# A change to a kernel

A Trainium2 kernel in raw Bass. Each change is traced through the code before it is run; then its result is given, and at the end why.

## The inputs

From the reference program:

~~~python
kernel_name = 'mk_adaln_d1_jaxref_r4_b88a9c'
~~~

The reference program's inputs, by name, type and shape:

~~~text
L0_attn_x: float32 [8, 512, 256]
L0_attn_in_proj_w: float32 [1024, 256]
L0_attn_conv_w: float32 [512, 4]
L0_attn_conv_b: float32 [512]
L0_attn_x_proj_w: float32 [48, 512]
L0_attn_dt_proj_w: float32 [512, 16]
L0_attn_dt_proj_b: float32 [512]
L0_attn_A_log: float32 [512, 16]
L0_attn_D: float32 [512]
L0_attn_out_proj_w: float32 [256, 512]
L0_attn_ln1_w: float32 [256]
L0_attn_ln1_b: float32 [256]
L0_attn_ffn_w1: float32 [512, 256]
L0_attn_ffn_b1: float32 [512]
L0_attn_ffn_w2: float32 [256, 512]
L0_attn_ffn_b2: float32 [256]
L0_attn_ln2_w: float32 [256]
L0_attn_ln2_b: float32 [256]
L0_ffn_gate_w: float32 [256, 8]
L0_ffn_gate_b: float32 [8]
L0_ffn_w1: float32 [8, 256, 1024]
L0_ffn_b1: float32 [8, 1024]
L0_ffn_w2: float32 [8, 1024, 256]
L0_ffn_b2: float32 [8, 256]
L0_c: float32 [8, 256]
L0_wmod: float32 [256, 1536]
~~~

## The kernel

This version passes the check below. Parts that the changes do not touch are left out, as marked.

~~~python
import concourse.bass as bass
from concourse import mybir
from contextlib import ExitStack
B, L, DM = 8, 512, 256
DI, DS, DC, DTR = 512, 16, 4, 16
NE, FF = 8, 1024
P = 128
TT = L // P
FT = DM // P
JT = DI // P
UNITS = JT * DS
SLOT = 2
NSLOT = UNITS // SLOT
PAIRS = UNITS // 2
NBX = 3
NHC = 4
# ... lines 17 to 26 stand in the diff
U32 = mybir.dt.uint32
I32 = mybir.dt.int32
ALU = mybir.AluOpType
ACT = mybir.ActivationFunctionType
AX = mybir.AxisListType
def wait(engine, sem, value):
    if isinstance(value, int) and value <= 0:
        return
    engine.wait_ge(sem, value)
def wait_apart(engine, sem, value, long_done):
    if not isinstance(value, int):
        value = engine.to_reg(value)
    engine.wait_ge(long_done, 1)
    wait(engine, sem, value)
class Ordered:
    def __init__(self, engine, sem, n):
        self.engine, self.sem, self.n, self.at = engine, sem, n, 0
# ... lines 44 to 46 left out
    def settle(self, seq):
        wait(self.engine, self.sem, seq * self.n + self.at)
    def settle_apart(self, seq, long_done):
        wait_apart(self.engine, self.sem, seq * self.n + self.at, long_done)
# ... lines 51 to 58 stand in the diff
            return ctx.enter_context(nc.sbuf_tensor(name, shape, dt))
        def sem(name):
            return ctx.enter_context(nc.semaphore(name))
        w_in = sb("w_in", [P, FT, 2 * DI])
# ... lines 63 to 72 left out
        f1_b = sb("f1_b", [P, JT])
        ln1_w = sb("ln1_w", [P, FT])
        ln1_b = sb("ln1_b", [P, FT])
        a_neg = sb("a_neg", [P, JT, DS])
# ... lines 77 to 84 stand in the diff
        h_t = sb("h_t", [P, FT, L])
        h_res = sb("h_res", [P, FT, L])
        xs = sb("xs", [P, 2, JT, L])
        zs = sb("zs", [P, JT, L])
        x_dbl = sb("x_dbl", [DTR + 2 * DS, L])
        soft = sb("soft", [P, L])
# ... lines 91 to 94 left out
        c_bc = sb("c_bc", [P, DS, L])
# ... lines 96 to 102 left out
        x1 = sb("x1", [P, TT, DM])
        h3 = sb("h3", [P, TT, RW])
# ... lines 105 to 127 left out
        cond_t = flat_b[:, 3072:3072 + FT * B].rearrange("p (k b) -> p k b", k=FT)
        mod8 = flat_b[0:B, 3328:3328 + 6 * DM].rearrange("p (k n) -> p k n", k=6)
        row8 = flat_b[0:B, 4864:4864 + 5 * DM].rearrange("p (k n) -> p k n", k=5)
        ln2w8 = flat_b[0:B, 6144:6144 + DM]
        ln2b8 = flat_b[0:B, 6400:6400 + DM]
        mag8 = flat_b[0:B, 6656:6656 + 2 * DM].rearrange("p (k n) -> p k n", k=2)
# ... lines 134 to 141 stand in the diff
        bp = [ctx.enter_context(nc.psum_tensor(f"bp{i}", [P, L], F32)) for i in range(2)]
        loaded = sem("loaded")
        rows_stored = sem("rows_stored")
        inits_stored = sem("inits_stored")
        x_loaded = sem("x_loaded")
        res_loaded = sem("res_loaded")
        bc_stored = sem("bc_stored")
        bc_loaded = [sem(f"bc_loaded{g}") for g in range(4)]
        x1_stored = sem("x1_stored")
# ... lines 151 to 205 left out
        slots_ready = sem("slots_ready")
# ... lines 207 to 211 left out
        pp_own = sem("pp_own")
# ... lines 213 to 215 left out
        def program(engine, prelude, front, gates, back, scan, last_front=None):
# ... lines 217 to 233 left out
        def _(sp):
            def prelude():
                for dst, src in (
# ... lines 237 to 254 left out
                    (gate_b[:, :], t["gate_b"]),
                    (ln2w8, t["ln2_w"].to_broadcast([B, DM])),
                    (ln2b8, t["ln2_b"].to_broadcast([B, DM])),
                    (ident[:, :], t["ident"]),
# ... lines 259 to 277 stand in the diff
            def store_bc(s):
                sp.wait_ge(xdbl_ready, s + 1)
                sp.dma_start(d["bc"], x_dbl[DTR:DTR + 2 * DS, :]).then_inc(bc_stored, 16)
                sp.wait_ge(bc_stored, 16 * (s + 1))
            def load_bc(g):
                def step(s):
                    wait(sp, hc_ready, s * UNITS - (UNITS - (JT - 1) * DS - 4 * (g + 1)))
                    n = slice(4 * g, 4 * g + 4)
                    for dst, at in ((b_bc, 0), (c_bc, DS)):
                        src = d["bc"][at + 4 * g:at + 4 * g + 4, :].unsqueeze(0).to_broadcast([P, 4, L])
                        sp.dma_start(dst[:, n, :], src).then_inc(bc_loaded[g], 16)
                return step
            def load_res(s):
                wait(sp, x1_stored, 16 * s)
                wait(sp, n3_ready, s)
# ... lines 293 to 302 stand in the diff
                    gates={}, back={2: [load_res], 20: [store_x1]}, scan=lambda s, n: None)
            sp.wait_ge(x1_stored, 16 * B)
        @block.gpsimd
        def _(pool):
# ... lines 307 to 314 stand in the diff
                last.then_inc(pool_set, 1)
            def softplus(j):
                def step(s):
                    par = s % 2
                    pool.wait_ge(log_ready, s * JT + j + 1)
                    pool.wait_ge(relu_ready, s * JT + j + 1)
                    wait(pool, exp_done, (s - 1) * UNITS + (j + 1) * DS)
                    nc.gpsimd.tensor_tensor(dt[:, j, :], relu_dt[:, :], soft[:, :], ALU.add).then_inc(dt_ready, 1)
                    pool.wait_ge(dt_ready, s * JT + j + 1)
                    nc.gpsimd.tensor_tensor(u[:, j, :], dt[:, j, :], xs[:, par, j, :], ALU.mult).then_inc(u_ready, 1)
                return step
            def copy_res(s):
                wait(pool, out_full, s)
                wait_apart(pool, h_ready, FT * (s + 1), pool_set)
                nc.gpsimd.tensor_copy(h_res[:, :, :], h_t[:, :, :]).then_inc(res_copied, 1)
            def gate_y(j):
                def step(s):
                    pool.wait_ge(y_read, JT * s + j + 1)
                    pool.wait_ge(z_ready, s + 1)
                    nc.gpsimd.tensor_tensor(yg[:, j, :], yg[:, j, :], zs[:, j, :], ALU.mult).then_inc(y_gated, 1)
                return step
            def row(k):
                return mod_row[:, k, :].unsqueeze(1).to_broadcast([P, TT, DM])
            def residual(s):
                pool.wait_ge(n2_ready, s + 1)
                pool.wait_ge(res_loaded, 32 * (s + 1))
# ... lines 341 to 344 left out
                nc.gpsimd.tensor_tensor(x1[:, :, :], norm[:, :, :], x1[:, :, :], ALU.add).then_inc(x1_ready, 1)
            def modulate(s):
# ... lines 347 to 349 left out
                wait(pool, scattered, 16 * 2 * TT * s)
                nc.gpsimd.tensor_tensor(h3[:, :, 0:DM], norm[:, :, :], row(3), ALU.add).then_inc(h3_ready, 1)
                own.finish()
            def scatter(s):
                wait_apart(pool, slots_ready, s + 1, pool_set)
# ... lines 355 to 359 left out
            def products(s, n):
# ... lines 361 to 366 left out
                wait(pool, scan_done, UNITS * s + back_to)
                nc.gpsimd.tensor_tensor(bx[:, q % NBX, :, :], u[:, j, :].unsqueeze(1).to_broadcast([P, 2, L]),
                                        b_bc[:, st:st + 2, :], ALU.mult).then_inc(bx_ready, 1)
            program(pool, prelude,
                    front={26: [softplus(0)]},
                    gates={2: [softplus(1)], 4: [softplus(2)], 6: [softplus(3)], 8: [copy_res],
# ... lines 373 to 375 left out
            pool.wait_ge(scattered, 16 * 2 * TT * B)
        @block.scalar
        def _(act):
            def prelude():
# ... lines 380 to 385 left out
                nc.scalar.activation(a_neg[:, :, :], a_neg[:, :, :], ACT.Identity, scale=-1.0,
                                     bias=zero_bias[:, 0:1]).then_inc(a_ready, 1)
                act.wait_ge(a_ready, 2)
            def guess(sem_in, n_in, k_in, sem_out, lnv_, rstd_):
                def step(s):
                    act.wait_ge(sem_in, n_in * s + k_in)
                    nc.scalar.activation(rstd_, lnv_, ACT.Ln, bias=zero_bias[:, 0:1]).then_inc(sem_out, 1)
                    act.wait_ge(sem_out, 2 * (n_in * s + k_in) - 1)
                    nc.scalar.activation(rstd_, rstd_, ACT.Exp, scale=-0.5, bias=zero_bias[:, 0:1]).then_inc(sem_out, 1)
                return step
            def hidden(s):
# ... lines 397 to 400 left out
                for f in range(FT):
                    nc.scalar.activation(h_t[:, f, :], fp[f][:, :], ACT.Identity, scale=mod_now[:, 2 + f:3 + f],
                                         bias=mod_now[:, f:f + 1]).then_inc(h_ready, 1)
            def tap(j):
                def step(s):
                    if j == 0:
                        wait(act, u_ready, JT * (s - 1))
                        wait(act, y_read, JT * (s - 1))
                    wait_apart(act, xin_full, JT * s + j + 1, consts_set)
                    nc.scalar.activation(xs[:, s % 2, j, :], fp[j % 2][:, :], ACT.Identity,
                                         scale=conv_w[:, j, DC - 1:DC], bias=conv_b[:, j:j + 1]).then_inc(tap_last, 1)
# ... lines 412 to 421 left out
            def copy_z(j):
                def step(s):
                    act.wait_ge(zin_full, JT * s + j + 1)
                    if j == 0:
                        wait(act, y_gated, JT * s)
                    nc.scalar.activation(zs[:, j, :], fp[(1, 1, 1, 0)[j]][:, :], ACT.Identity,
                                         bias=zero_bias[:, 0:1]).then_inc(z_copied, 1)
                return step
            def copy_xdbl(s):
# ... lines 431 to 433 left out
                nc.scalar.activation(x_dbl[:, :], fp[0][0:DTR + 2 * DS, :], ACT.Identity,
                                     bias=zero_bias[0:DTR + 2 * DS, 0:1]).then_inc(xdbl_ready, 1)
            def softlog(j):
                def step(s):
                    act.wait_ge(dt_full, JT * s + j + 1)
                    wait(act, dt_ready, JT * s + j)
                    nc.scalar.activation(soft[:, :], fp[(1, 0, 0, 0)[j]][:, :], ACT.Abs,
                                         bias=dt_b[:, j:j + 1]).then_inc(abs_taken, 1)
                    act.wait_ge(abs_taken, JT * s + j + 1)
                    nc.scalar.activation(soft[:, :], soft[:, :], ACT.Exp, scale=-1.0,
                                         bias=zero_bias[:, 0:1]).then_inc(a_own, 1)
                    act.wait_ge(a_own, JT * s + j + 1)
                    nc.scalar.activation(soft[:, :], soft[:, :], ACT.Ln, bias=ones[:, 0:1]).then_inc(log_ready, 1)
                return step
            def hidden2(s):
                act.wait_ge(n1t_full, s + 1)
                wait(act, logits_full, s)
                for f in range(FT):
                    nc.scalar.activation(h2_t[:, f, :], bp[f][:, :], ACT.Identity, scale=ln1_w[:, f:f + 1],
                                         bias=ln1_b[:, f:f + 1]).then_inc(h2_ready, 1)
            def copy_f1(j):
                def step(s):
                    act.wait_ge(f1_full, JT * s + j + 1)
                    if j == 0:
                        wait(act, f2_full, s)
                    nc.scalar.activation(f1[:, j, :], bp[j % 2][:, :], ACT.Identity,
                                         bias=f1_b[:, j:j + 1]).then_inc(f1_copied, 1)
                return step
            def copy_h3(s):
                act.wait_ge(h3t_full, s + 1)
                for f in range(FT):
                    nc.scalar.activation(h2_t[:, f, :], bp[f][:, :], ACT.Identity,
                                         bias=zero_bias[:, 0:1]).then_inc(h3t_ready, 1)
# ... lines 467 to 475 left out
            program(act, prelude,
# ... lines 477 to 479 left out
                    gates={1: [softlog(1)], 2: [copy_z(0)], 3: [softlog(2)], 4: [copy_z(1)],
# ... lines 481 to 487 left out
        def _(pe):
# ... lines 489 to 517 left out
            def x_in(j):
                def step(s):
                    pe.wait_ge(h_ready, FT * (s + 1))
                    if j >= 2:
                        pe.wait_ge(conv_done, JT * s + j - 1)
                    in_proj(fp[j % 2][:, :], j * P).then_inc(xin_full, 1)
                return step
            def z_in(j):
                def step(s):
                    if j == 0:
                        pe.wait_ge(relu_ready, JT * s + 1)
                    elif j == 3:
                        pe.wait_ge(relu_ready, JT * s + JT)
                    else:
                        pe.wait_ge(z_copied, JT * s + j)
                    in_proj(fp[(1, 1, 1, 0)[j]][:, :], DI + j * P).then_inc(zin_full, 1)
# ... lines 534 to 540 left out
            def dt_proj(j):
                def step(s):
                    pe.wait_ge(xdbl_ready, s + 1)
                    if j >= 2:
                        pe.wait_ge(relu_ready, JT * s + j)
                    nc.tensor.matmul(fp[(1, 0, 0, 0)[j]][:, :], w_dt[:, j * P:(j + 1) * P], x_dbl[0:DTR, :],
                                     start=True, stop=True).then_inc(dt_full, 1)
# ... lines 548 to 563 left out
            def ffn1(j):
                def step(s):
                    pe.wait_ge(h2_ready, FT * (s + 1))
                    if j >= 2:
                        pe.wait_ge(f1_copied, JT * s + j - 1)
                    for f in range(FT):
                        last = nc.tensor.matmul(bp[j % 2][:, :], w_f1[:, f, j * P:(j + 1) * P], h2_t[:, f, :],
                                                start=(f == 0), stop=(f == FT - 1))
                    last.then_inc(f1_full, 1)
# ... lines 573 to 584 left out
            def turn_h3(s):
                pe.wait_ge(h3_ready, s + 1)
                transposes(h3, bp).then_inc(h3t_full, 1)
            def gate(s):
                pe.wait_ge(h3t_ready, FT * (s + 1))
# ... lines 590 to 596 left out
            def rank(s):
# ... lines 598 to 600 left out
                nc.tensor.matmul(bp[1][:, TT * NE:2 * TT * NE], ones[:, :], m, start=True, stop=True).then_inc(rank_full, 1)
            def state_sum(s, n):
                for k in range(n * SLOT, (n + 1) * SLOT):
                    j, st = divmod(k, DS)
                    if st == 0:
                        wait(pe, y_read, JT * s + j)
# ... lines 607 to 612 left out
            program(pe, prelude_all,
                    front={11: [turn_x], 13: [x_in(0)], 14: [x_in(1)], 16: [x_in(2)], 17: [x_in(3)],
                           22: [x_proj], 24: [dt_proj(0)]},
                    gates={0: [dt_proj(1)], 1: [z_in(0)], 2: [dt_proj(2)], 3: [z_in(1)], 4: [dt_proj(3)],
# ... lines 617 to 621 left out
        def _(dve):
# ... lines 623 to 626 left out
            def link(ins):
                pre[0] += 1
                ins.then_inc(v0_own, 1)
                dve.wait_ge(v0_own, pre[0])
# ... lines 631 to 636 stand in the diff
                for k in range(3):
                    link(nc.vector.tensor_copy(mod8[:, 2 * k:2 * k + 2, :].rearrange("p k n -> p (k n)"), ss[k][0:B, :]))
                nc.vector.tensor_copy(mod_col[:, 0:2, :].rearrange("p k b -> p (k b)"),
                                      ysum[:, 0:2 * B]).then_inc(mod_copied, 1)
                nc.vector.tensor_scalar(mod_col[:, 2:4, :].rearrange("p k b -> p (k b)"), ysum[:, 2 * B:4 * B],
                                        1.0, None, ALU.add).then_inc(mod_copied, 1)
# ... lines 643 to 654 left out
                nc.vector.tensor_copy(row8[:, 4, :], mag8[:, 1, :]).then_inc(rows_ready, 1)
            def row_stats(s, o, src, eps, var_sem, bufs):
# ... lines 657 to 665 left out
                nc.vector.tensor_scalar(lnv_[:, :], mv_[:, :, 1], eps, None, ALU.add).then_inc(var_sem, 1)
            def row_norm(s, o, src, dst, log_sem, log_at, ready, bufs):
# ... lines 668 to 686 left out
            def norm_x(s):
                row_norm(s, own_front, lambda q: xrow[:, q, :], lambda q: xrow[:, q, :],
                         ln0_log, 2 * (s + 1), x_normed, front_bufs)
                wait(dve, h_ready, FT * s)
                nc.vector.tensor_copy(mod_now[:, :], mod_col[:, :, s]).then_inc(mod_copied, 1)
                own_front.finish()
            def conv(j):
                def step(s):
                    dve.wait_ge(tap_last, JT * s + j + 1)
                    for k in range(1, DC):
                        dst = xs[:, s % 2, j, k:L]
                        ins = nc.vector.scalar_tensor_tensor(dst, fp[j % 2][:, 0:L - k], conv_w[:, j, DC - 1 - k:DC - k],
                                                             dst, ALU.mult, ALU.add)
                        if k < DC - 1:
                            ins.then_inc(tap_own, 1)
                            dve.wait_ge(tap_own, (JT * s + j) * (DC - 2) + k)
                        else:
                            ins.then_inc(conv_done, 1)
                return step
            def relu(j):
                def step(s):
                    dve.wait_ge(abs_taken, JT * s + j + 1)
                    wait(dve, dt_ready, JT * s + j)
                    nc.vector.tensor_scalar(relu_dt[:, :], fp[(1, 0, 0, 0)[j]][:, :], dt_b[:, j:j + 1], 0.0,
                                            ALU.add, ALU.max).then_inc(relu_ready, 1)
                return step
            def read_y(j):
                def step(s):
                    dve.wait_ge(y_summed, UNITS * s + (j + 1) * DS)
                    if j == 0:
                        wait(dve, out_full, s)
                    nc.vector.scalar_tensor_tensor(yg[:, j, :], xs[:, s % 2, j, :], d_skip[:, j:j + 1], ysum[:, :],
                                                   ALU.mult, ALU.add).then_inc(y_read, 1)
# ... lines 720 to 725 left out
            def norm1(s):
                wait(dve, h3_ready, s)
                row_norm(s, own, half, lambda q: norm[:, q, :], ln_log, 6 * s + 2, n1_ready, back_bufs)
            def leaky(s):
                dve.wait_ge(f1_copied, JT * (s + 1))
                nc.vector.scalar_tensor_tensor(f1[:, :, :], f1[:, :, :], SLOPE, f1[:, :, :],
                                               ALU.mult, ALU.max).then_inc(f1_ready, 1)
# ... lines 733 to 743 left out
            def top2(s):
# ... lines 745 to 761 left out
                nc.vector.tensor_tensor(picks[:, :, :], pick1[:, :, :], pick2[:, :, :], ALU.add).then_inc(picks_ready, 1)
            def slots(s):
                dve.wait_ge(rank_full, s + 1)
                wait(dve, scattered, 16 * 2 * TT * s)
# ... lines 766 to 770 left out
                for q in range(TT):
                    nc.vector.tensor_tensor(slot_f[:, q, :], slot_f[:, q, :], count[:, :], ALU.add)
                    own.done(nc.vector.tensor_tensor(count[:, :], count[:, :], of_tile[:, q, :], ALU.add))
                    own.settle(s)
                for k, pick in enumerate((pick1, pick2)):
                    own.done(nc.vector.tensor_tensor(prod[:, :, :], slot_f[:, :, :], pick[:, :, :], ALU.mult))
# ... lines 777 to 786 stand in the diff
                if k % 2 == 0:
                    dve.wait_ge(bx_ready, PAIRS * s + k // 2 + 1)
                bank = ss[k % NSS][:, :]
                nc.vector.tensor_tensor_scan(bank, bank, bx[:, (k // 2) % NBX, k % 2, :], 0.0,
                                             ALU.mult, ALU.add).then_inc(scan_done, 1)
            def times_c(k, s):
# ... lines 793 to 795 left out
                wait(dve, y_summed, UNITS * s + k + 1 - NHC)
                nc.vector.tensor_tensor(hc[:, k % NHC, :], ss[k % NSS][:, :], c_bc[:, k % DS, :],
                                        ALU.mult).then_inc(hc_ready, 1)
# ... lines 799 to 805 left out
            program(dve, prelude,
                    front={6: [stats_x], 9: [norm_x], 15: [conv(0)], 16: [conv(1)], 18: [conv(2)], 19: [conv(3)], 25: [relu(0)]},
                    gates={1: [relu(1)], 3: [relu(2)], 5: [relu(3)], 8: [read_y(0)], 16: [read_y(1)], 24: [read_y(2)]},
                    back={0: [read_y(3)], 4: [stats1], 7: [norm1], 14: [leaky], 16: [stats2], 18: [norm2],
# ... lines 810 to 816 stand in the diff
    ctx = ExitStack()
    with ctx:
        def sb(name, shape, dt=F32):
            return ctx.enter_context(nc.sbuf_tensor(name, shape, dt))
        def ps(name):
            return ctx.enter_context(nc.psum_tensor(name, [P, 512], F32))
        def sem(name):
            return ctx.enter_context(nc.semaphore(name))
# ... lines 825 to 830 left out
        one8 = sb("one8", [1, NE])
        origin = sb("origin", [1, NE])
        owned = sb("owned", [1, NTILE, NE])
        under = sb("under", [1, NTILE, NE])
# ... lines 835 to 852 stand in the diff
        consts_in = sem("consts_in")
# ... lines 854 to 943 stand in the diff
                    for m in (2 * c, 2 * c + 1):
# ... lines 945 to 955 stand in the diff
                pe.wait_ge(rows_in[par], 16 * (i + 1))
                wait(pe, rows_t_ready, j - 1)
                for f in range(FT):
                    for k in range(RB):
                        last = nc.tensor.transpose(turn[par][:, f * ROWS + k * P:f * ROWS + (k + 1) * P],
                                                   rows[par][:, k, f * P:(f + 1) * P], ident[:, :])
# ... lines 962 to 968 stand in the diff
                        for f in range(FT):
                            last = nc.tensor.matmul(up[c][:, (m % 2) * ROWS:(m % 2 + 1) * ROWS],
                                                    w1[par][:, f, m * P:(m + 1) * P], rows_t[par][:, f, :],
# ... lines 972 to 978 stand in the diff
                    for m in range(MT):
# ... lines 980 to 998 stand in the diff
            def link(ins):
                n[0] += 1
                ins.then_inc(tab_own, 1)
                dve.wait_ge(tab_own, n[0])
            dve.wait_ge(consts_in, 48)
# ... lines 1004 to 1020 left out
            link(nc.vector.tensor_tensor(under[:, :, :], owned[:, :, :], per_tile(e_iota8[0:1, :]), ALU.mult))
            link(nc.vector.tensor_reduce(tab_f[:, NTILE:2 * NTILE], under[:, :, :], AX.X, ALU.add))
            link(nc.vector.tensor_scalar(row_f[:, 2, :], tile_no[:, :], float(ROWS), -float(IDLE_ROW),
                                         ALU.mult, ALU.add))
            link(nc.vector.tensor_tensor(row_f[:, 2, :], row_f[:, 2, :], row_f[:, 0, :], ALU.mult))
            link(nc.vector.scalar_tensor_tensor(tab_f[:, 0:NTILE], row_f[:, 2, :], float(IDLE_ROW), row_f[:, 1, :],
# ... lines 1027 to 1077 stand in the diff
    import concourse.bacc as bacc
    from concourse.bass_utils import run_bass_kernel_spmd
    a = {k: np.asarray(v) for k, v in inputs.items()}
    m = {k[len("L0_attn_"):]: v for k, v in a.items() if k.startswith("L0_attn_")}
# ... lines 1082 to 1108 left out
~~~

## The check

Each version is built for the chip and then run in the instruction-level simulator with its race detector on. The run must end, and the outputs must be finite and agree with the reference within bounds. A version can fail by a data race, a semaphore race, a deadlock, NaN or inf, wrong values, a read of memory that it has not written, or a refusal by the build. The simulator fills memory that was never written with NaN and refuses most reads of bytes that still belong to an earlier tile.

## Change 1, to the kernel above

~~~diff
--- before.py
+++ after.py
@@ -17,10 +17,9 @@
 NSS = 3
 ROWS = 256
 CAP = B * L + ROWS
-NTILE = 2 * B * L // ROWS + NE
+NTILE = (2 * B * L + NE * (ROWS - 1)) // ROWS
 IDLE_ROW = NE * CAP
-DUMP = B * L
-RW = DM + 1
+RW = DM + 2
 LN_EPS_OUT, LN_EPS_IN = 1e-5, 1e-12
 SLOPE = 0.01
 F32 = mybir.dt.float32
@@ -51,8 +50,9 @@
     def finish(self):
         assert self.at == self.n, (self.at, self.n)
         self.at = 0
-def scan_program(nc, t, d, keep):
-    ident, ones, e_iota8, e_base, count = (keep[k] for k in ("ident", "ones", "e_iota8", "e_base", "count"))
+def scan_program(nc, t, d, out, keep):
+    ident, ones, zero_bias, e_iota8, e_base, count = (
+        keep[k] for k in ("ident", "ones", "zero_bias", "e_iota8", "e_base", "count"))
     ctx = ExitStack()
     with ctx:
         def sb(name, shape, dt=F32):
@@ -77,8 +77,7 @@
         f2_b = sb("f2_b", [1, DM])
         gate_b = sb("gate_b", [1, NE])
         before = sb("before", [P, P])
-        zero_bias = sb("zero_bias", [P, 1])
-        token_no = sb("token_no", [P, TT])
+        token_no = sb("token_no", [P, 2, TT])
         mod_col = sb("mod_col", [P, 4, B])
         mod_now = sb("mod_now", [P, 4])
         xrow = sb("xrow", [P, TT, DM])
@@ -134,8 +133,7 @@
         sgn8 = flat_b[0:B, 7168:7168 + 2 * DM].rearrange("p (k n) -> p k n", k=2)
         flat_c = c_bc[:, :, :].rearrange("p n l -> p (n l)")
         pad_rows = flat_c[:, 0:2 * RW].rearrange("p (k n) -> p k n", k=2)
-        pad_no = flat_c[:, 1024:1025]
-        zeros = flat_c[:, 2048:2048 + DM]
+        pad_no = flat_c[:, 1024:1026]
         ss = [ctx.enter_context(nc.psum_tensor(f"ss{i}", [P, L], F32)) for i in range(NSS)]
         ysum = ctx.enter_context(nc.psum_tensor("ysum", [P, L], F32))
         fp = [ctx.enter_context(nc.psum_tensor(f"fp{i}", [P, L], F32)) for i in range(2)]
@@ -259,19 +257,19 @@
                     (before[:, :], t["before"]),
                     (e_base[:, :], t["e_base"].to_broadcast([P, NE])),
                     (e_iota8[:, :], t["e_iota"].to_broadcast([P, NE])),
-                    (token_no[:, :], t["token_no"]),
+                    (token_no[:, 0, :], t["token_no"]),
                 ):
                     sp.dma_start(dst, src).then_inc(loaded, 16)
                 sp.wait_ge(rows_ready, 1)
-                sp.dma_start(d["mod_rows"], row8).then_inc(rows_stored, 16)
-                sp.wait_ge(rows_stored, 16)
+                sp.dma_start(d["mod_rows"], row8[:, 0:4, :]).then_inc(rows_stored, 16)
+                sp.dma_start(d["gate_rows"][0:B, :], row8[:, 4, :]).then_inc(rows_stored, 16)
                 sp.wait_ge(pool_set, 1)
-                zsrc = zeros.unsqueeze(1).to_broadcast([P, (DUMP + P) // P, DM])
-                sp.dma_start(d["acc"].rearrange("(k p) n -> p k n", p=P), zsrc).then_inc(inits_stored, 16)
+                sp.dma_start(d["gate_rows"][B:B + 1, :], pad_rows[0:1, 0, 0:DM]).then_inc(rows_stored, 16)
+                sp.wait_ge(rows_stored, 48)
                 sp.dma_start(d["region"][IDLE_ROW:IDLE_ROW + ROWS, :].rearrange("(k p) n -> p k n", p=P),
                              pad_rows).then_inc(inits_stored, 16)
                 sp.dma_start(d["pads"], pad_rows).then_inc(inits_stored, 16)
-                sp.wait_ge(inits_stored, 48)
+                sp.wait_ge(inits_stored, 32)
             def load_x(s):
                 wait(sp, x_normed, s)
                 sp.dma_start(xrow[:, :, :], t["x"][s, :, :].rearrange("(k p) n -> p k n", p=P)).then_inc(x_loaded, 16)
@@ -293,10 +291,10 @@
                 wait(sp, h3_ready, s)
                 sp.dma_start(x1[:, :, :], t["x"][s, :, :].rearrange("(k p) n -> p k n", p=P)).then_inc(res_loaded, 16)
                 sp.dma_start(mod_row[:, :, :],
-                             d["mod_rows"][bass.ds(s, 1), 0:4, :].to_broadcast([P, 4, DM])).then_inc(res_loaded, 16)
+                             d["mod_rows"][bass.ds(s, 1), :, :].to_broadcast([P, 4, DM])).then_inc(res_loaded, 16)
             def store_x1(s):
                 sp.wait_ge(x1_ready, s + 1)
-                sp.dma_start(d["x1"][s, :, :].rearrange("(k p) n -> p k n", p=P), x1[:, :, :]).then_inc(x1_stored, 16)
+                sp.dma_start(out[s, :, :].rearrange("(k p) n -> p k n", p=P), x1[:, :, :]).then_inc(x1_stored, 16)
             program(sp, prelude,
                     front={0: [load_x], 24: [store_bc], 26: [load_bc(0)], 27: [load_bc(1)],
                            29: [load_bc(2)], 31: [load_bc(3)]},
@@ -307,8 +305,8 @@
             own = Ordered(pool, p_own, 3)
             def prelude():
                 nc.gpsimd.memset(flat_c[:, 0:4096], 0.0).then_inc(pp_own, 1)
-                pool.wait_ge(pp_own, 1)
-                nc.gpsimd.iota(pad_no.bitcast(U32), [[0, 1]], base=DUMP, channel_multiplier=1).then_inc(pp_own, 1)
+                nc.gpsimd.iota(pad_no[:, 0:1].bitcast(U32), [[0, 1]], base=0, channel_multiplier=1)
+                nc.gpsimd.iota(pad_no[:, 1:2].bitcast(U32), [[0, 1]], base=B, channel_multiplier=0).then_inc(pp_own, 1)
                 pool.wait_ge(pp_own, 2)
                 for k in range(2):
                     last = nc.gpsimd.tensor_copy(pad_rows[:, k, DM:RW].bitcast(U32), pad_no.bitcast(U32))
@@ -631,6 +629,7 @@
             def prelude():
                 nc.vector.memset(ones[:, :], 1.0)
                 nc.vector.memset(zero_bias[:, :], 0.0)
+                nc.vector.memset(token_no[:, 1, :], 0.0)
                 nc.vector.memset(count[:, :], 0.0).then_inc(consts_set, 1)
                 dve.wait_ge(loaded, 16 * NW)
                 dve.wait_ge(mod_full, 2)
@@ -777,10 +776,12 @@
                     own.settle(s)
                     own.done(nc.vector.tensor_reduce(slot_s[:, k, :], prod[:, :, :], AX.X, ALU.add))
                     own.settle(s)
-                nc.vector.tensor_copy(h3[:, :, DM].bitcast(U32), token_no[:, :])
+                for k in range(2):
+                    nc.vector.tensor_copy(h3[:, :, DM + k].bitcast(U32), token_no[:, k, :])
                 own.done(nc.vector.tensor_copy(slot_i[:, :, :], slot_s[:, :, :]))
                 own.settle(s)
-                nc.vector.tensor_scalar(token_no[:, :], token_no[:, :], float(L), None, ALU.add).then_inc(slots_ready, 1)
+                nc.vector.tensor_scalar(token_no[:, 0, :], token_no[:, 0, :], float(L), None, ALU.add)
+                nc.vector.tensor_scalar(token_no[:, 1, :], token_no[:, 1, :], 1.0, None, ALU.add).then_inc(slots_ready, 1)
                 own.finish()
             def recur(k, s):
                 dve.wait_ge(exp_done, UNITS * s + k + 1)
@@ -810,7 +811,7 @@
                           21: [stats3], 23: [norm3], 28: [top2], 30: [slots]},
                     scan=scans)
 def expert_program(nc, t, d, out, keep):
-    ident, e_iota8, e_base, count = (keep[k] for k in ("ident", "e_iota8", "e_base", "count"))
+    ident, zero_bias, e_iota8, e_base, count = (keep[k] for k in ("ident", "zero_bias", "e_iota8", "e_base", "count"))
     RB = ROWS // P
     MT = FF // P
     STEPS = B * L // ROWS
@@ -835,18 +836,20 @@
         row_f = sb("row_f", [1, 3, NTILE])
         tab_f = sb("tab_f", [1, 2 * NTILE + NE])
         tab = sb("tab", [1, 2 * NTILE + NE], I32)
-        pads = sb("pads", [P, RB, RW])
+        w1_all = sb("w1_all", [P, NE, FT * FF])
+        w2_all = sb("w2_all", [P, NE, MT * DM])
+        b1_all = sb("b1_all", [P, NE, MT])
+        b2_all = sb("b2_all", [P, NE, DM])
         rows = [sb(f"rows{i}", [P, RB, RW]) for i in range(2)]
         w1 = [sb(f"w1_{i}", [P, FT, FF]) for i in range(2)]
         w2 = [sb(f"w2_{i}", [P, MT, DM]) for i in range(2)]
         b1 = [sb(f"b1_{i}", [P, MT]) for i in range(2)]
-        b2 = [sb(f"b2_{i}", [P, DM]) for i in range(2)]
         rows_t = [sb(f"rows_t{i}", [P, FT, ROWS]) for i in range(2)]
+        tokens = [sb(f"tokens{i}", [P, RB, 2], U32) for i in range(2)]
+        gates = [sb(f"gates{i}", [P, RB, DM]) for i in range(2)]
         hidden = [sb(f"hidden{i}", [P, MT, ROWS]) for i in range(2)]
+        pads = hidden[0][:, :, :].rearrange("p m n -> p (m n)")[:, 0:RB * RW].rearrange("p (k n) -> p k n", k=RB)
         result = [sb(f"result{i}", [P, RB, DM]) for i in range(2)]
-        acc = [sb(f"acc{i}", [P, TT, DM]) for i in range(2)]
-        x1 = [sb(f"x1_{i}", [P, TT, DM]) for i in range(2)]
-        gb = [sb(f"gb{i}", [P, DM]) for i in range(2)]
         up = [ps(f"up{i}") for i in range(4)]
         turn = [ps(f"turn{i}") for i in range(2)]
         down = [ps(f"down{i}") for i in range(2)]
@@ -854,90 +857,98 @@
         tab_own = sem("tab_own")
         tab_ready = sem("tab_ready")
         padded = sem("padded")
+        experts_in = sem("experts_in")
         rows_in = [sem(f"rows_in{i}") for i in range(2)]
-        w1_in = [sem(f"w1_in{i}") for i in range(2)]
-        w2_in = [sem(f"w2_in{i}") for i in range(2)]
+        w1_ready = sem("w1_ready")
+        w2_ready = sem("w2_ready")
         turned = sem("turned")
         rows_t_ready = sem("rows_t_ready")
+        gates_in = [sem(f"gates_in{i}") for i in range(2)]
         up_full = sem("up_full")
         hidden_ready = sem("hidden_ready")
         down_full = sem("down_full")
+        biased = sem("biased")
         result_ready = sem("result_ready")
         added = sem("added")
-        final_in = [sem(f"final_in{i}") for i in range(2)]
-        scaled = sem("scaled")
-        final_ready = sem("final_ready")
-        out_stored = [sem(f"out_stored{i}") for i in range(2)]
         block = ctx.enter_context(nc.Block())
+        PAIRS_OF_TILES = NTILE // 2
+        assert NTILE % 2 == 1
+        def tile_loop(engine, step):
+            step(0, 0, 0)
+            step(1, 1, 0)
+            with engine.Fori(0, PAIRS_OF_TILES - 1) as i:
+                step(2 * i + 2, 0, i + 1)
+                step(2 * i + 3, 1, i + 1)
+            step(NTILE - 1, 0, PAIRS_OF_TILES)
+        def expert_of(engine, j):
+            return engine.value_load(tab[0:1, bass.ds(j + NTILE, 1)], min_val=0, max_val=NE - 1)
         @block.sync
         def _(sp):
             sp.dma_start(steps[:, :], t["steps"]).then_inc(consts_in, 16)
             sp.dma_start(tile_no[:, :], t["tile_no"]).then_inc(consts_in, 16)
-            sp.dma_start(pads[:, :, :], d["pads"]).then_inc(consts_in, 16)
+            sp.dma_start(pads, d["pads"]).then_inc(consts_in, 16)
             sp.wait_ge(consts_in, 48)
             sp.wait_ge(tab_ready, 1)
             for e in range(NE):
                 end = sp.value_load(tab[0:1, 2 * NTILE + e:2 * NTILE + e + 1], min_val=0, max_val=NE * CAP - ROWS)
                 sp.dma_start(d["region"][bass.ds(end, ROWS), :].rearrange("(k p) n -> p k n", p=P),
-                             pads[:, :, :]).then_inc(padded, 16)
+                             pads).then_inc(padded, 16)
             sp.wait_ge(padded, 16 * NE)
-            def load_tile(j, par, i):
+            def load_rows(j, par, i):
                 row = sp.value_load(tab[0:1, bass.ds(j, 1)], min_val=0, max_val=IDLE_ROW)
-                e = sp.value_load(tab[0:1, bass.ds(j + NTILE, 1)], min_val=0, max_val=NE - 1)
-                wait(sp, added, 32 * (j - 1))
+                wait(sp, rows_t_ready, j - 1)
                 sp.dma_start(rows[par][:, :, :],
                              d["region"][bass.ds(row, ROWS), :].rearrange("(k p) n -> p k n", p=P)).then_inc(rows_in[par], 16)
-                sp.dma_start(w1[par][:, :, :],
-                             t["w1"][e, :, :].rearrange("(k p) n -> p k n", p=P)).then_inc(w1_in[par], 16)
-                sp.dma_start(b1[par][:, :], t["b1"][e, :, :]).then_inc(w1_in[par], 16)
-                sp.dma_start(w2[par][:, :, :],
-                             t["w2"][e, :, :].rearrange("(k p) n -> p k n", p=P)).then_inc(w2_in[par], 16)
-                sp.dma_start(b2[par][:, :], t["b2"][bass.ds(e, 1), :].to_broadcast([P, DM])).then_inc(w2_in[par], 16)
-            load_tile(0, 0, 0)
-            load_tile(1, 1, 0)
-            with sp.Fori(0, NTILE // 2 - 1) as i:
-                load_tile(2 * i + 2, 0, i + 1)
-                load_tile(2 * i + 3, 1, i + 1)
-            sp.wait_ge(added, 32 * NTILE)
-            def load_final(s, par):
-                wait(sp, out_stored[par], 16 * (s // 2))
-                sp.dma_start(acc[par][:, :, :],
-                             d["acc3"][s, :, :].rearrange("(k p) n -> p k n", p=P)).then_inc(final_in[par], 16)
-                sp.dma_start(x1[par][:, :, :],
-                             d["x1"][s, :, :].rearrange("(k p) n -> p k n", p=P)).then_inc(final_in[par], 16)
-                sp.dma_start(gb[par][:, :],
-                             d["mod_rows"][s, 4:5, :].to_broadcast([P, DM])).then_inc(final_in[par], 16)
-            for s in range(B):
-                load_final(s, s % 2)
-                if s:
-                    sp.wait_ge(final_ready, s)
-                    sp.dma_start(out[s - 1, :, :].rearrange("(k p) n -> p k n", p=P),
-                                 acc[(s - 1) % 2][:, :, :]).then_inc(out_stored[(s - 1) % 2], 16)
-            sp.wait_ge(final_ready, B)
-            sp.dma_start(out[B - 1, :, :].rearrange("(k p) n -> p k n", p=P),
-                         acc[(B - 1) % 2][:, :, :]).then_inc(out_stored[(B - 1) % 2], 16)
-            for par in range(2):
-                sp.wait_ge(out_stored[par], 16 * (B // 2))
+            tile_loop(sp, load_rows)
         @block.gpsimd
         def _(pool):
+            def load_gates(j, par):
+                wait(pool, result_ready, j - 1)
+                for k in range(RB):
+                    wait_apart(pool, rows_t_ready, j + 1, tab_ready)
+                    nc.gpsimd.indirect_dma_start(
+                        gates[par][:, k, :], None, d["gate_rows"],
+                        bass.IndirectOffsetOnAxis(tokens[par][:, k, 1:2], 0)).then_inc(gates_in[par], 16)
             def add_rows(j, par):
                 pool.wait_ge(result_ready, j + 1)
                 for k in range(RB):
                     wait_apart(pool, added, RB * 16 * j + 16 * k, tab_ready)
                     nc.gpsimd.indirect_dma_start(
-                        d["acc"], bass.IndirectOffsetOnAxis(rows[par][:, k, DM:RW].bitcast(U32), 0),
+                        d["out_rows"], bass.IndirectOffsetOnAxis(tokens[par][:, k, 0:1], 0),
                         result[par][:, k, :], None, compute_op=ALU.add).then_inc(added, 16)
+            load_gates(0, 0)
+            load_gates(1, 1)
             add_rows(0, 0)
-            add_rows(1, 1)
-            with pool.Fori(0, NTILE // 2 - 1) as i:
+            with pool.Fori(0, PAIRS_OF_TILES - 1) as i:
+                load_gates(2 * i + 2, 0)
+                add_rows(2 * i + 1, 1)
+                load_gates(2 * i + 3, 1)
                 add_rows(2 * i + 2, 0)
-                add_rows(2 * i + 3, 1)
-            pool.wait_ge(added, 32 * NTILE)
+            load_gates(NTILE - 1, 0)
+            add_rows(NTILE - 2, 1)
+            add_rows(NTILE - 1, 0)
+            pool.wait_ge(added, RB * 16 * NTILE)
         @block.scalar
         def _(act):
+            for e in range(NE):
+                for dst, src in (
+                    (w1_all[:, e, :].rearrange("p (k n) -> p k n", k=FT), t["w1"][e, :, :].rearrange("(k p) n -> p k n", p=P)),
+                    (b1_all[:, e, :], t["b1"][e, :, :]),
+                    (w2_all[:, e, :].rearrange("p (k n) -> p k n", k=MT), t["w2"][e, :, :].rearrange("(k p) n -> p k n", p=P)),
+                    (b2_all[:, e, :], t["b2"][e:e + 1, :].to_broadcast([P, DM])),
+                ):
+                    act.dma_start(dst, src).then_inc(experts_in, 16)
+            act.wait_ge(tab_ready, 1)
+            def copy_w2(j, par, i):
+                e = expert_of(act, j)
+                act.wait_ge(experts_in, 64 * (e + 1))
+                wait_apart(act, down_full, j - 1, tab_ready)
+                nc.scalar.activation(w2[par][:, :, :].rearrange("p m n -> p (m n)"),
+                                     w2_all[:, bass.ds(e, 1), :].rearrange("p o n -> p (o n)"), ACT.Identity,
+                                     bias=zero_bias[:, 0:1]).then_inc(w2_ready, 1)
             def relu(j, par, i):
-                act.wait_ge(w1_in[par], 32 * (i + 1))
-                if not isinstance(j, int):
+                act.wait_ge(w1_ready, j + 1)
+                if not isinstance(j, int) or j > 1:
                     act.wait_ge(down_full, j - 1)
                 for c in range(4):
                     act.wait_ge(up_full, 4 * j + c + 1)
@@ -945,11 +956,10 @@
                         last = nc.scalar.activation(hidden[par][:, m, :], up[c][:, (m % 2) * ROWS:(m % 2 + 1) * ROWS],
                                                     ACT.Relu, bias=b1[par][:, m:m + 1])
                     last.then_inc(hidden_ready, 1)
-            relu(0, 0, 0)
-            relu(1, 1, 0)
-            with act.Fori(0, NTILE // 2 - 1) as i:
-                relu(2 * i + 2, 0, i + 1)
-                relu(2 * i + 3, 1, i + 1)
+            def tile(j, par, i):
+                copy_w2(j, par, i)
+                relu(j, par, i)
+            tile_loop(act, tile)
         @block.tensor
         def _(pe):
             def turn_rows(j, par, i):
@@ -962,7 +972,7 @@
                 last.then_inc(turned, 1)
             def up_product(j, par, i):
                 pe.wait_ge(rows_t_ready, j + 1)
-                pe.wait_ge(w1_in[par], 32 * (i + 1))
+                pe.wait_ge(w1_ready, j + 1)
                 for c in range(4):
                     wait(pe, hidden_ready, 4 * j - 4 + c + 1)
                     for m in (2 * c, 2 * c + 1):
@@ -972,7 +982,7 @@
                                                     start=(f == 0), stop=(f == FT - 1))
                     last.then_inc(up_full, 1)
             def down_product(j, par, i):
-                pe.wait_ge(w2_in[par], 32 * (i + 1))
+                pe.wait_ge(w2_ready, j + 1)
                 pe.wait_ge(hidden_ready, 4 * (j + 1))
                 wait(pe, result_ready, j - 1)
                 for k in range(RB):
@@ -980,19 +990,19 @@
                         last = nc.tensor.matmul(down[par][:, k * DM:(k + 1) * DM], hidden[par][:, m, k * P:(k + 1) * P],
                                                 w2[par][:, m, :], start=(m == 0), stop=(m == MT - 1))
                 last.then_inc(down_full, 1)
-            def pair(i, more_tiles):
+            def pair(i, following=True):
                 up_product(2 * i, 0, i)
                 turn_rows(2 * i + 1, 1, i)
                 down_product(2 * i, 0, i)
                 up_product(2 * i + 1, 1, i)
-                if more_tiles:
-                    turn_rows(2 * i + 2, 0, i + 1)
+                turn_rows(2 * i + 2, 0, i + 1)
                 down_product(2 * i + 1, 1, i)
             turn_rows(0, 0, 0)
-            pair(0, True)
-            with pe.Fori(0, NTILE // 2 - 2) as i:
-                pair(i + 1, True)
-            pair(NTILE // 2 - 1, False)
+            pair(0)
+            with pe.Fori(0, PAIRS_OF_TILES - 1) as i:
+                pair(i + 1)
+            up_product(NTILE - 1, 0, PAIRS_OF_TILES)
+            down_product(NTILE - 1, 0, PAIRS_OF_TILES)
         @block.vector
         def _(dve):
             n = [0]
@@ -1027,51 +1037,56 @@
                                                 ALU.add, ALU.add))
             link(nc.vector.tensor_tensor(tab_f[:, 2 * NTILE:], e_base[0:1, :], count[0:1, :], ALU.add))
             nc.vector.tensor_copy(tab[:, :], tab_f[:, :]).then_inc(tab_ready, 1)
-            def copy_rows(j, par):
+            dve.wait_ge(tab_ready, 1)
+            def copy_rows(j, par, i):
                 dve.wait_ge(turned, j + 1)
                 wait(dve, up_full, 4 * (j - 1))
-                nc.vector.tensor_copy(rows_t[par][:, :, :].rearrange("p f n -> p (f n)"),
-                                      turn[par][:, :]).then_inc(rows_t_ready, 1)
-            def bias_rows(j, par, i):
-                dve.wait_ge(w2_in[par], 32 * (i + 1))
+                nc.vector.tensor_copy(rows_t[par][:, :, :].rearrange("p f n -> p (f n)"), turn[par][:, :])
+                wait(dve, added, RB * 16 * (j - 1))
+                nc.vector.tensor_copy(tokens[par][:, :, :], rows[par][:, :, DM:RW].bitcast(U32)).then_inc(rows_t_ready, 1)
+            def copy_w1(j, par, i):
+                e = expert_of(dve, j)
+                dve.wait_ge(experts_in, 64 * (e + 1))
+                wait_apart(dve, hidden_ready, 4 * (j - 1), tab_ready)
+                nc.vector.tensor_copy(b1[par][:, :], b1_all[:, bass.ds(e, 1), :].rearrange("p o n -> p (o n)"))
+                nc.vector.tensor_copy(w1[par][:, :, :].rearrange("p m n -> p (m n)"),
+                                      w1_all[:, bass.ds(e, 1), :].rearrange("p o n -> p (o n)")).then_inc(w1_ready, 1)
+            def finish_rows(j, par, i):
+                e = expert_of(dve, j)
                 dve.wait_ge(down_full, j + 1)
-                wait(dve, added, 32 * (j - 1))
+                wait(dve, added, RB * 16 * (j - 1))
                 nc.vector.tensor_tensor(result[par][:, :, :], down[par][:, :].rearrange("p (k n) -> p k n", k=RB),
-                                        b2[par][:, :].unsqueeze(1).to_broadcast([P, RB, DM]),
-                                        ALU.add).then_inc(result_ready, 1)
-            def pair(i, more_tiles):
-                copy_rows(2 * i + 1, 1)
-                bias_rows(2 * i, 0, i)
-                if more_tiles:
-                    copy_rows(2 * i + 2, 0)
-                bias_rows(2 * i + 1, 1, i)
-            copy_rows(0, 0)
-            pair(0, True)
-            with dve.Fori(0, NTILE // 2 - 2) as i:
-                pair(i + 1, True)
-            pair(NTILE // 2 - 1, False)
-            for s in range(B):
-                par = s % 2
-                dve.wait_ge(final_in[par], 48 * (s // 2 + 1))
-                nc.vector.tensor_tensor(acc[par][:, :, :], acc[par][:, :, :],
-                                        gb[par][:, :].unsqueeze(1).to_broadcast([P, TT, DM]), ALU.mult).then_inc(scaled, 1)
-                dve.wait_ge(scaled, s + 1)
-                nc.vector.tensor_tensor(acc[par][:, :, :], acc[par][:, :, :], x1[par][:, :, :],
-                                        ALU.add).then_inc(final_ready, 1)
+                                        b2_all[:, bass.ds(e, 1), :].to_broadcast([P, RB, DM]), ALU.add).then_inc(biased, 1)
+                dve.wait_ge(gates_in[par], 16 * RB * (i + 1))
+                dve.wait_ge(biased, j + 1)
+                nc.vector.tensor_tensor(result[par][:, :, :], result[par][:, :, :], gates[par][:, :, :],
+                                        ALU.mult).then_inc(result_ready, 1)
+            def prepare(j, par, i):
+                copy_rows(j, par, i)
+                copy_w1(j, par, i)
+            def pair(i):
+                prepare(2 * i + 1, 1, i)
+                finish_rows(2 * i, 0, i)
+                prepare(2 * i + 2, 0, i + 1)
+                finish_rows(2 * i + 1, 1, i)
+            prepare(0, 0, 0)
+            pair(0)
+            with dve.Fori(0, PAIRS_OF_TILES - 1) as i:
+                pair(i + 1)
+            finish_rows(NTILE - 1, 0, PAIRS_OF_TILES)
 def build(nc, t, out):
     d = {
-        "mod_rows": nc.dram_tensor("mod_rows", (B, 5, DM), F32).ap(),
+        "mod_rows": nc.dram_tensor("mod_rows", (B, 4, DM), F32).ap(),
+        "gate_rows": nc.dram_tensor("gate_rows", (B + 1, DM), F32).ap(),
         "bc": nc.dram_tensor("bc", (2 * DS, L), F32).ap(),
-        "x1": nc.dram_tensor("x1_rows", (B, L, DM), F32).ap(),
         "region": nc.dram_tensor("region", (IDLE_ROW + ROWS, RW), F32).ap(),
         "pads": nc.dram_tensor("pad_tile", (P, 2, RW), F32).ap(),
-        "acc": nc.dram_tensor("expert_sum", (DUMP + P, DM), F32).ap(),
+        "out_rows": out.rearrange("s l n -> (s l) n"),
     }
-    d["acc3"] = d["acc"][0:B * L, :].rearrange("(s l) n -> s l n", s=B)
     with ExitStack() as ctx:
         keep = {name: ctx.enter_context(nc.sbuf_tensor(name, [P, n], F32)) for name, n in
-                (("ident", P), ("ones", P), ("e_iota8", NE), ("e_base", NE), ("count", NE))}
-        scan_program(nc, t, d, keep)
+                (("ident", P), ("ones", P), ("zero_bias", 1), ("e_iota8", NE), ("e_base", NE), ("count", NE))}
+        scan_program(nc, t, d, out, keep)
         expert_program(nc, t, d, out, keep)
 def kernel(**inputs):
     import numpy as np
~~~

### Trace

1. Hunks in order.
   - Constants: `NTILE` becomes (8192 + 8·255)//256 = 39, `RW` 258, `DUMP` gone.
   - `zero_bias` moves to `keep`; `token_no` becomes [P, 2, TT].
   - `pad_no` is two columns; `zeros` is gone.
   - SP prelude: `gate_rows` stores, `rows_stored` waited at 48, `inits_stored` at 32.
   - `store_x1` writes `out`.
   - Pool prelude: one wait removed, two iotas.
   - DVE: extra memset, two index columns in `h3`, two `token_no` updates.
   - Expert buffers: `w1_all`, `w2_all`, `b1_all`, `b2_all`, `tokens`, `gates`; `pads` aliases `hidden[0]`.
   - Semaphores: `experts_in`, `w1_ready`, `w2_ready`, `gates_in`, `biased`.
   - All five expert programs are rewritten; the final pass is removed.

2. Space in the expert program, in bytes per partition. `w1_all` and `w2_all` take 65536 each, `b1_all` 256, `b2_all` 8192: 139520. `rows` 4128, `w1` and `w2` 16384 each, `b1` 64, `rows_t` 4096, `tokens` 32, `gates` 4096, `hidden` 16384, `result` 4096 bring it to 205184. `keep` adds 512+512+4+96 = 1124. `one8` and `origin` add 64, `owned` and `under` 2496, `row_f` 468, `tab_f` and `tab` 688: 210024. Against about 208 KiB, about 2,800 bytes remain for lines 825 to 830, which are left out. No overflow is shown.

3. Pool prelude: does losing `pool.wait_ge(pp_own, 1)` let the iotas race the memset? The memset of `flat_c[:, 0:4096]` covers columns 1024 and 1025, which the iotas then write. All are Pool instructions on the same partitions. The Trainium skill says core k starts instruction N+1 as soon as it finishes its share of N, and the hazard it names is a read of another core's partitions. Here each core overwrites only its own. The read of `pad_no` follows `pool.wait_ge(pp_own, 2)`. This leaves a small doubt over write after write, not a finding.

4. SP prelude: `rows_ready` covers `row8`. `pool_set` precedes the read of `pad_rows[0:1, 0, 0:DM]`, and 48 is the total of three DMAs. `gate_rows` has B+1 = 9 rows, and row 8 is zero. Pads carry token p and gate index 8, so they add (finite)·0 to rows 0..127. Pad tokens within one 128-row block are distinct. A clash with a real token below 128 needs an expert with very few rows, which cannot be told from the printed lines.

5. `token_no`: column 0 is loaded by DMA, column 1 by memset. Both updates follow reads on the same engine, and the next sequence's `slots` waits on `scattered`, which follows `slots_ready`. `h3` columns 256 and 257 fit RW = 258. `zero_bias` is still written in the scan prelude before use, and the same tensor stays live in `keep`.

6. `pads` over `hidden[0]`: `relu(0)` needs `up_full`, which needs `rows_t_ready`, `turned` and `rows_in[0]`, and that DMA is issued after `sp.wait_ge(padded, 16 * NE)`. The alias is ordered.

7. Trip counts: `PAIRS_OF_TILES` = 19. `tile_loop` runs 0, 1, then i = 0..17 giving 2..37, then 38. PE runs pairs 0..18 and finishes 38. Pool loads gates 0, 1, then 2..37, then 38, and adds 0, 1..36, 37, 38. The counts agree.

8. Deadlock check.
   - First tiles: `prepare(1)` needs `turned` 2 and `added` 0. `finish_rows(0)` needs `down_full` 1 and `gates_in[0]` 32, which `load_gates(0)` supplies after `rows_t_ready` 1.
   - `prepare(2)` needs `up_full` 4, `added` 32 and `hidden_ready` 4. `add_rows(0)` precedes `load_gates(2)` in Pool, so `added` 32 arrives.
   - Middle, tile 20: `load_gates(20)` needs `result_ready` 19 and `rows_t_ready` 21, and `prepare(20)` needs `added` 608, tiles 0..18, issued before it in Pool.
   - Last: `add_rows(38)` needs `result_ready` 39, from the closing `finish_rows`. No cycle appears.

9. Reuse of buffers: `rows[par]` waits `rows_t_ready` j−1, which covers both the transposes and the token copy of tile j−2. `w1` and `b1` wait `hidden_ready` 4(j−1); `w2` waits `down_full` j−1; `tokens` and `result` wait `added` 32(j−1); `gates` wait `result_ready` j−1. `gates_in[par]` takes two DMAs per tile and is waited at the full 32(i+1); the next pair on that parity is issued only after consumption. These hold.

10. `experts_in` is different. ACT issues 8·4 = 32 DMAs back to back, `act.dma_start(dst, src).then_inc(experts_in, 16)`, with no wait between them, all on one semaphore, total 512. Readers then do `act.wait_ge(experts_in, 64 * (e + 1))` and `dve.wait_ge(experts_in, 64 * (e + 1))`. Does 64 prove that expert 0's four loads have landed? The 64 may be made up of increments from expert 1's small `b1` load, or from engines that ran ahead on later loads. The Trainium skill's DMA page says completion is not FIFO per issuing engine, and that two in-flight DMAs sharing one semaphore can let an intermediate wait pass early. It asks for one semaphore per in-flight slot.

11. Does anything else order those loads before their reads? `tab_ready` comes from the table computation, not from the loads; `rows_t_ready` and `turned` concern region rows. For e = 0 at `copy_w1(0)`, the only gate on `w1_all[:, 0]` is the value 64 out of 512. Only e = 7, with 512, waits for the total. Tile 0 belongs to a low expert if that expert has tokens, so an intermediate wait is executed on any ordinary distribution. Elsewhere the code keeps concurrent loads apart, with `bc_loaded[g]` and `rows_in[par]`, or waits for the total, as with `padded` 16·NE. The suspicion in step 10 stands.

12. Other operands: `bass.ds(e, 1)` on `b2_all`, broadcast to [P, RB, DM], has an SBUF input beside one PSUM input, which is legal. `copy_w2` on ScalarE is SBUF to SBUF. The gather reads DRAM `gate_rows` from GpSimd, as indirect DMA requires. The accumulating adds to `out_rows` are serialised by `added`, and `x1_stored` is waited in full in the scan part.

13. Weighing: the certain flaw in the code is the intermediate wait on `experts_in`, which increments of different unordered DMAs can meet. Its consequence, a read of `w1_all` beside its load, is a data race, but the wait itself is met first. The Pool overwrite in step 3 is a lesser doubt. The forecast is a semaphore race, with a pass possible only if DMAs of one queue are counted as ordered.

Verdict before the run: it fails with a semaphore race (chance of passing: 24 in 100).

### Result

The version failed with a data race.

~~~text
RaceCondition: Single-core race (core 0)
WRITE(c_bc) without proper synchronization with prior op WRITE(c_bc) which is Pool instruction #5, but this WRITE is only synchronized with Pool instructions through #4.
Prior Instruction I-217 :  PL Memset out=[dt.float32@c_bc_set:[[8192, 128], [1, 4096]]] mode=Const constant=0  update:S[pp_own]++1
Current Instruction I-218 :  PL Iota out=[dt.uint32@c_bc_set+1024:[[8192, 128], [1, 1]]] pattern=[[0, 1]] base=0 channel_multiplier=1 
~~~

## Trying a fix

The message says the Iota I-218 (`base=0`, output at `c_bc_set+1024`) overwrites bytes of the Memset I-217, which is Pool instruction #5, while it is synchronized only through Pool #4. The memset covers `flat_c[:, 0:4096]`, and `pad_no` is columns 1024 and 1025 of it. The memset increments `pp_own` to 1, but change 1 removed `pool.wait_ge(pp_own, 1)`, so nothing waits for it before either iota writes. The later wait for 2 protects the `tensor_copy` instructions, not the iotas. Step 3 saw this overlap and left it as a doubt. One repair is to order the memset before both iotas. The removed wait, put back in front of the first, does so; the iotas write different columns and need no wait between them. No other printed place shows this slip.

~~~diff
--- before.py
+++ after.py
@@ -306,4 +306,5 @@
             def prelude():
                 nc.gpsimd.memset(flat_c[:, 0:4096], 0.0).then_inc(pp_own, 1)
+                pool.wait_ge(pp_own, 1)
                 nc.gpsimd.iota(pad_no[:, 0:1].bitcast(U32), [[0, 1]], base=0, channel_multiplier=1)
                 nc.gpsimd.iota(pad_no[:, 1:2].bitcast(U32), [[0, 1]], base=B, channel_multiplier=0).then_inc(pp_own, 1)
~~~

The memset alone brings `pp_own` to 1, so the restored wait is reachable and orders both iotas after it. The second iota still brings the count to 2 for the copies, so no count changes and no space is used. The patch brings no deadlock. The remaining risk is a fault that the first one hid: the intermediate waits on `experts_in` at 64·(e+1), while all 32 loads are in flight, may be reported as a semaphore race. Chance of passing: 36 in 100.

The patched version failed with a semaphore race.

~~~text
SemaphoreRace: Activation (I-6643) waits for semaphore $178 experts_in >= 64, which can be met by Activation (I-6596) (incremented it to 16), Activation (I-6597) (incremented it to 32), Activation (I-6598) (incremented it to 48), Activation (I-6599) (incremented it to 64) and also by Activation (I-6624) (incremented it to 464), Activation (I-6625) (incremented it to 480), Activation (I-6626) (incremented it to 496), Activation (I-6627) (incremented it to 512): on hardware the wait may pass after either.
~~~

### A second try, on top of the first

The run shows the first fault gone; the one it hid is the suspicion of steps 10 and 11. The Activation wait I-6643 is `experts_in` >= 64. I-6596 to I-6599, expert 0's four loads, bring the count to 64, but increments of I-6624 to I-6627, expert 7's, can meet it too. All 8·4 = 32 loads are issued on one semaphore with no wait between, so later increments are ordered neither after the wait nor after the counted ones. Only 64·8 = 512 is unambiguous. `copy_w1` has the same intermediate wait on the vector engine. Since `e` is read at run time, a Python list of semaphores cannot be indexed by it, and both waits should ask for the total, as `padded` does.

~~~diff
--- before.py
+++ after.py
@@ -943,5 +943,5 @@
             def copy_w2(j, par, i):
                 e = expert_of(act, j)
-                act.wait_ge(experts_in, 64 * (e + 1))
+                act.wait_ge(experts_in, 64 * NE)
                 wait_apart(act, down_full, j - 1, tab_ready)
                 nc.scalar.activation(w2[par][:, :, :].rearrange("p m n -> p (m n)"),
@@ -1048,5 +1048,5 @@
             def copy_w1(j, par, i):
                 e = expert_of(dve, j)
-                dve.wait_ge(experts_in, 64 * (e + 1))
+                dve.wait_ge(experts_in, 64 * NE)
                 wait_apart(dve, hidden_ready, 4 * (j - 1), tab_ready)
                 nc.vector.tensor_copy(b1[par][:, :], b1_all[:, bass.ds(e, 1), :].rearrange("p o n -> p (o n)"))
~~~

All 32 increments of 16 are needed to reach 512, so no later one can stand in, and every slice of `w1_all`, `b1_all`, `w2_all` and `b2_all` has landed before its first read. The loads depend on no expert tile, and ACT issues them before its first wait, so no deadlock follows. Buffers and counts stay as they were. What remains is a further hidden fault, in the gathers, the `added` waits or the pad rows; most of those traced in steps 8 and 9 hold. Chance of passing: 66 in 100.

The patched version passed the check.

The run confirms both restored orders together; neither wait in `copy_w2` and `copy_w1` was tested alone, and the patched version was not run on a chip. Both races are cured, but with more order than needed: tile 0 now waits for all 32 loads, so the overlap of early tiles with later experts' loads is given up. A semaphore per expert, waited at 64 in turn by an engine that then raises one counter, should keep it.

## Why change 1 failed

The first rule comes from the message: order on the Pool queue alone is not counted as synchronization, even between two writes. Before the change, `pool.wait_ge(pp_own, 1)` gave that order.

The second rule concerns a wait for at least a count. An increment that it did not count and that can stand in for counted ones is safe only when it is ordered after the wait or after the increments that were counted. The Trainium skill (DMA: Bandwidth & Descriptors) says that two DMAs in flight on one semaphore can fill each other's count. Before the change, `w1_in[par]` and `w2_in[par]` were waited at both loads' total, and the next loads on them were held back by `added`.

Harm from the Pool overwrite on a chip is unclear. Both operands start at partition 0, and the same core serves a given partition in each, so each core overwrites its own share. For the weights the harm is plain: a copy may read `w1_all` or `w2_all` before its load has landed.

The trace in hindsight. Step 3 was the failing place. It asked the right question about the removed wait, then set it aside as "a small doubt". The unchecked assumption was that writes by the same core to its own partitions count as ordered. The hazard that it cited is about reads across cores and cannot clear a write after a write, and the kernel had a semaphore wait exactly there.

Step 13 ranked wrongly. It left the Pool overwrite as "a lesser doubt" and forecast a semaphore race. The memset and iota stand in the prelude of `scan_program`, which `build` calls before `expert_program`, and the first run ended there with a data race.

Steps 10 and 11 were right: once the first fault was gone, the next run ended on the `experts_in` wait that they had found. The patched version waits for the total and passes. The verdict that change 1 fails holds; only the kind of the first failure was missed.

To carry over. When a change removes a semaphore wait between two Pool instructions whose outputs overlap, treat the overwrite as unordered unless another wait or an explicit drain covers the first one's completion. Rank it by how early it executes in the run, and keep the later suspicions, since the first fault hides them.
